# Rewritten feature path of the CIN tower: embeddings split on GpSimd into three bf16 parts, bf16 transpose and selection matmuls on TensorE, re-phased pipeline and PSUM bank plan

A Trainium2 kernel in raw Bass, reviewed for correctness before it was run.

## The reference

~~~python
import numpy as np
import jax
import jax.numpy as jnp
def _softmax(x, axis=-1):
    return jax.nn.softmax(x, axis=axis)
def _gelu(x):
    return jax.nn.gelu(x, approximate=True)
def _silu(x):
    return jax.nn.silu(x)
def _sigmoid(x):
    return jax.nn.sigmoid(x)
def _layernorm(x, axis=-1, eps=1e-05):
    m = jnp.mean(x, axis=axis, keepdims=True)
    v = jnp.var(x, axis=axis, keepdims=True)
    return (x - m) / jnp.sqrt(v + eps)
def _scatter_add(tgt, idx, src, axis=0):
    return tgt.at[idx].add(src)
def _segment_sum(src, seg, n):
    return jax.ops.segment_sum(src, seg, n)
kernel_name = 'mk_dlrm_tower_d1_rec_r8_c673d0'
def setup_inputs(seed: int=0):
    np.random.seed(seed)
    _w = jnp.asarray
    def _rec_inputs():
        import jax
        import jax.numpy as jnp
        _tk = jax.random.key(seed)
        dense_ctx = jax.random.normal(jax.random.fold_in(_tk, 190), (1024, 16), jnp.float32)
        ids = jnp.stack([jax.random.randint(jax.random.fold_in(_tk, 200 + f), (1024,), 0, v, jnp.int32) for f, v in enumerate([1250, 125000, 1000, 1000, 1250, 1000, 1250, 1000, 1250, 1250, 1250, 12500, 125000, 1250, 1250, 1000, 12500, 1250, 1250, 125000, 1000, 1250, 1000, 12500, 1000, 1000, 1250, 1250, 12500, 1000, 1000, 12500])], axis=1)
        tbl_0 = 0.05 * jax.random.normal(jax.random.fold_in(_tk, 500 + 0), (1250, 64), jnp.float32)
        tbl_1 = 0.05 * jax.random.normal(jax.random.fold_in(_tk, 500 + 1), (125000, 64), jnp.float32)
        tbl_2 = 0.05 * jax.random.normal(jax.random.fold_in(_tk, 500 + 2), (1000, 64), jnp.float32)
        tbl_3 = 0.05 * jax.random.normal(jax.random.fold_in(_tk, 500 + 3), (1000, 64), jnp.float32)
        tbl_4 = 0.05 * jax.random.normal(jax.random.fold_in(_tk, 500 + 4), (1250, 64), jnp.float32)
        tbl_5 = 0.05 * jax.random.normal(jax.random.fold_in(_tk, 500 + 5), (1000, 64), jnp.float32)
        tbl_6 = 0.05 * jax.random.normal(jax.random.fold_in(_tk, 500 + 6), (1250, 64), jnp.float32)
        tbl_7 = 0.05 * jax.random.normal(jax.random.fold_in(_tk, 500 + 7), (1000, 64), jnp.float32)
        tbl_8 = 0.05 * jax.random.normal(jax.random.fold_in(_tk, 500 + 8), (1250, 64), jnp.float32)
        tbl_9 = 0.05 * jax.random.normal(jax.random.fold_in(_tk, 500 + 9), (1250, 64), jnp.float32)
        tbl_10 = 0.05 * jax.random.normal(jax.random.fold_in(_tk, 500 + 10), (1250, 64), jnp.float32)
        tbl_11 = 0.05 * jax.random.normal(jax.random.fold_in(_tk, 500 + 11), (12500, 64), jnp.float32)
        tbl_12 = 0.05 * jax.random.normal(jax.random.fold_in(_tk, 500 + 12), (125000, 64), jnp.float32)
        tbl_13 = 0.05 * jax.random.normal(jax.random.fold_in(_tk, 500 + 13), (1250, 64), jnp.float32)
        tbl_14 = 0.05 * jax.random.normal(jax.random.fold_in(_tk, 500 + 14), (1250, 64), jnp.float32)
        tbl_15 = 0.05 * jax.random.normal(jax.random.fold_in(_tk, 500 + 15), (1000, 64), jnp.float32)
        tbl_16 = 0.05 * jax.random.normal(jax.random.fold_in(_tk, 500 + 16), (12500, 64), jnp.float32)
        tbl_17 = 0.05 * jax.random.normal(jax.random.fold_in(_tk, 500 + 17), (1250, 64), jnp.float32)
        tbl_18 = 0.05 * jax.random.normal(jax.random.fold_in(_tk, 500 + 18), (1250, 64), jnp.float32)
        tbl_19 = 0.05 * jax.random.normal(jax.random.fold_in(_tk, 500 + 19), (125000, 64), jnp.float32)
        tbl_20 = 0.05 * jax.random.normal(jax.random.fold_in(_tk, 500 + 20), (1000, 64), jnp.float32)
        tbl_21 = 0.05 * jax.random.normal(jax.random.fold_in(_tk, 500 + 21), (1250, 64), jnp.float32)
        tbl_22 = 0.05 * jax.random.normal(jax.random.fold_in(_tk, 500 + 22), (1000, 64), jnp.float32)
        tbl_23 = 0.05 * jax.random.normal(jax.random.fold_in(_tk, 500 + 23), (12500, 64), jnp.float32)
        tbl_24 = 0.05 * jax.random.normal(jax.random.fold_in(_tk, 500 + 24), (1000, 64), jnp.float32)
        tbl_25 = 0.05 * jax.random.normal(jax.random.fold_in(_tk, 500 + 25), (1000, 64), jnp.float32)
        tbl_26 = 0.05 * jax.random.normal(jax.random.fold_in(_tk, 500 + 26), (1250, 64), jnp.float32)
        tbl_27 = 0.05 * jax.random.normal(jax.random.fold_in(_tk, 500 + 27), (1250, 64), jnp.float32)
        tbl_28 = 0.05 * jax.random.normal(jax.random.fold_in(_tk, 500 + 28), (12500, 64), jnp.float32)
        tbl_29 = 0.05 * jax.random.normal(jax.random.fold_in(_tk, 500 + 29), (1000, 64), jnp.float32)
        tbl_30 = 0.05 * jax.random.normal(jax.random.fold_in(_tk, 500 + 30), (1000, 64), jnp.float32)
        tbl_31 = 0.05 * jax.random.normal(jax.random.fold_in(_tk, 500 + 31), (12500, 64), jnp.float32)
        _rk = jax.random.fold_in(_tk, 7)
        W_top1 = 0.0693375 * jax.random.normal(jax.random.fold_in(_tk, 801), (208, 512), jnp.float32)
        W_top2 = 0.0441942 * jax.random.normal(jax.random.fold_in(_tk, 802), (512, 256), jnp.float32)
        W_top3 = 0.0625 * jax.random.normal(jax.random.fold_in(_tk, 803), (256, 1), jnp.float32)
        b_top1 = jnp.zeros((512,), jnp.float32)
        b_top2 = jnp.zeros((256,), jnp.float32)
        return (dense_ctx, ids, tbl_0, tbl_1, tbl_2, tbl_3, tbl_4, tbl_5, tbl_6, tbl_7, tbl_8, tbl_9, tbl_10, tbl_11, tbl_12, tbl_13, tbl_14, tbl_15, tbl_16, tbl_17, tbl_18, tbl_19, tbl_20, tbl_21, tbl_22, tbl_23, tbl_24, tbl_25, tbl_26, tbl_27, tbl_28, tbl_29, tbl_30, tbl_31, W_top1, b_top1, W_top2, b_top2, W_top3)
    dense_ctx, ids, tbl_0, tbl_1, tbl_2, tbl_3, tbl_4, tbl_5, tbl_6, tbl_7, tbl_8, tbl_9, tbl_10, tbl_11, tbl_12, tbl_13, tbl_14, tbl_15, tbl_16, tbl_17, tbl_18, tbl_19, tbl_20, tbl_21, tbl_22, tbl_23, tbl_24, tbl_25, tbl_26, tbl_27, tbl_28, tbl_29, tbl_30, tbl_31, W_top1, b_top1, W_top2, b_top2, W_top3 = _rec_inputs()
    def _L0_rec_setup():
        import jax, jax.numpy as jnp
        import numpy as np
        B, F, D = (256, 32, 64)
        LAYER_SIZE = (128, 128)
        def _cin_layer(h, x0, W, b):
            bsz, H, d = h.shape
            M = x0.shape[1]
            z = jnp.einsum('bhd,bmd->bhmd', h, x0).reshape(bsz, H * M, d)
            out = jnp.einsum('bcd,oc->bod', z, W) + b[None, :, None]
            return jax.nn.relu(out)
        key = jax.random.key(seed)
        k1, k2, k3 = jax.random.split(key, 3)
        inputs = jax.random.normal(k1, (B, F, D), dtype=jnp.float32)
        W0 = jax.random.normal(k2, (LAYER_SIZE[0], F * F), dtype=jnp.float32) * 0.03
        b0 = jnp.zeros((LAYER_SIZE[0],), dtype=jnp.float32)
        W1 = jax.random.normal(k3, (LAYER_SIZE[1], LAYER_SIZE[0] // 2 * F), dtype=jnp.float32) * 0.03
        b1 = jnp.zeros((LAYER_SIZE[1],), dtype=jnp.float32)
        return {'inputs': inputs, 'W0': W0, 'b0': b0, 'W1': W1, 'b1': b1}
    _L0_rec_all = _L0_rec_setup()
    _L0_rec_in = {k: v for k, v in _L0_rec_all.items() if k in ('W0', 'b0', 'W1', 'b1')}
    del _L0_rec_all
    return {'dense_ctx': dense_ctx, 'ids': ids, 'tbl_0': tbl_0, 'tbl_1': tbl_1, 'tbl_2': tbl_2, 'tbl_3': tbl_3, 'tbl_4': tbl_4, 'tbl_5': tbl_5, 'tbl_6': tbl_6, 'tbl_7': tbl_7, 'tbl_8': tbl_8, 'tbl_9': tbl_9, 'tbl_10': tbl_10, 'tbl_11': tbl_11, 'tbl_12': tbl_12, 'tbl_13': tbl_13, 'tbl_14': tbl_14, 'tbl_15': tbl_15, 'tbl_16': tbl_16, 'tbl_17': tbl_17, 'tbl_18': tbl_18, 'tbl_19': tbl_19, 'tbl_20': tbl_20, 'tbl_21': tbl_21, 'tbl_22': tbl_22, 'tbl_23': tbl_23, 'tbl_24': tbl_24, 'tbl_25': tbl_25, 'tbl_26': tbl_26, 'tbl_27': tbl_27, 'tbl_28': tbl_28, 'tbl_29': tbl_29, 'tbl_30': tbl_30, 'tbl_31': tbl_31, 'W_top1': W_top1, 'b_top1': b_top1, 'W_top2': W_top2, 'b_top2': b_top2, 'W_top3': W_top3, 'L0_rec_W0': _L0_rec_in['W0'], 'L0_rec_b0': _L0_rec_in['b0'], 'L0_rec_W1': _L0_rec_in['W1'], 'L0_rec_b1': _L0_rec_in['b1']}
def reference(dense_ctx, ids, tbl_0, tbl_1, tbl_2, tbl_3, tbl_4, tbl_5, tbl_6, tbl_7, tbl_8, tbl_9, tbl_10, tbl_11, tbl_12, tbl_13, tbl_14, tbl_15, tbl_16, tbl_17, tbl_18, tbl_19, tbl_20, tbl_21, tbl_22, tbl_23, tbl_24, tbl_25, tbl_26, tbl_27, tbl_28, tbl_29, tbl_30, tbl_31, W_top1, b_top1, W_top2, b_top2, W_top3, L0_rec_W0, L0_rec_b0, L0_rec_W1, L0_rec_b1):
    import jax
    import jax.numpy as jnp
    def _L0_rec_ref(inputs, W0, b0, W1, b1):
        import jax, jax.numpy as jnp
        import numpy as np
        B, F, D = (256, 32, 64)
        LAYER_SIZE = (128, 128)
        def _cin_layer(h, x0, W, b):
            bsz, H, d = h.shape
            M = x0.shape[1]
            z = jnp.einsum('bhd,bmd->bhmd', h, x0).reshape(bsz, H * M, d)
            out = jnp.einsum('bcd,oc->bod', z, W) + b[None, :, None]
            return jax.nn.relu(out)
        out0 = _cin_layer(inputs, inputs, W0, b0)
        half = LAYER_SIZE[0] // 2
        next_hidden = out0[:, :half, :]
        direct0 = out0[:, half:, :]
        direct1 = _cin_layer(next_hidden, inputs, W1, b1)
        result = jnp.concatenate([direct0, direct1], axis=1)
        return jnp.sum(result, axis=-1)
    e = jnp.stack([tbl_0[ids[:, 0]], tbl_1[ids[:, 1]], tbl_2[ids[:, 2]], tbl_3[ids[:, 3]], tbl_4[ids[:, 4]], tbl_5[ids[:, 5]], tbl_6[ids[:, 6]], tbl_7[ids[:, 7]], tbl_8[ids[:, 8]], tbl_9[ids[:, 9]], tbl_10[ids[:, 10]], tbl_11[ids[:, 11]], tbl_12[ids[:, 12]], tbl_13[ids[:, 13]], tbl_14[ids[:, 14]], tbl_15[ids[:, 15]], tbl_16[ids[:, 16]], tbl_17[ids[:, 17]], tbl_18[ids[:, 18]], tbl_19[ids[:, 19]], tbl_20[ids[:, 20]], tbl_21[ids[:, 21]], tbl_22[ids[:, 22]], tbl_23[ids[:, 23]], tbl_24[ids[:, 24]], tbl_25[ids[:, 25]], tbl_26[ids[:, 26]], tbl_27[ids[:, 27]], tbl_28[ids[:, 28]], tbl_29[ids[:, 29]], tbl_30[ids[:, 30]], tbl_31[ids[:, 31]]], axis=1)
    z = _L0_rec_ref(e, L0_rec_W0, L0_rec_b0, L0_rec_W1, L0_rec_b1)
    z = z.reshape(z.shape[0], -1)
    h = jnp.concatenate([z, dense_ctx], axis=1)
    h = jnp.maximum(h @ W_top1 + b_top1, 0.0)
    h = jnp.maximum(h @ W_top2 + b_top2, 0.0)
    y = h @ W_top3
    return y
_drawn_inputs = setup_inputs
def setup_inputs(seed=0):
    import zlib
    import numpy as np
    out = dict(_drawn_inputs(seed))
    spreads = {'b_top1': (0.0, 2.0),
     'b_top2': (0.0, 2.0),
     'L0_rec_b0': (0.0, 0.1),
     'L0_rec_b1': (0.0, 0.584)}
    factors = {'tbl_0': 8.0,
     'tbl_1': 8.0,
     'tbl_2': 8.0,
     'tbl_3': 8.0,
     'tbl_4': 8.0,
     'tbl_5': 8.0,
     'tbl_6': 8.0,
     'tbl_7': 8.0,
     'tbl_8': 8.0,
     'tbl_9': 8.0,
     'tbl_10': 8.0,
     'tbl_11': 8.0,
     'tbl_12': 8.0,
     'tbl_13': 8.0,
     'tbl_14': 8.0,
     'tbl_15': 8.0,
     'tbl_16': 8.0,
     'tbl_17': 8.0,
     'tbl_18': 8.0,
     'tbl_19': 8.0,
     'tbl_20': 8.0,
     'tbl_21': 8.0,
     'tbl_22': 8.0,
     'tbl_23': 8.0,
     'tbl_24': 8.0,
     'tbl_25': 8.0,
     'tbl_26': 8.0,
     'tbl_27': 8.0,
     'tbl_28': 8.0,
     'tbl_29': 8.0,
     'tbl_30': 8.0,
     'tbl_31': 8.0,
     'L0_rec_W0': 8.0,
     'L0_rec_W1': 7.734,
     'dense_ctx': 8.0}
    for name, (base, spread) in spreads.items():
        noise = np.random.default_rng([zlib.crc32(name.encode()), seed]).standard_normal(out[name].shape)
        drawn = base * np.exp(spread * noise) if base else spread * noise
        out[name] = jnp.asarray(drawn.astype(out[name].dtype))
    for name, factor in factors.items():
        out[name] = (out[name] * factor).astype(out[name].dtype)
    return out
~~~

## The kernel before

This version passed the check below.

~~~python
import numpy as np
import concourse.bass as bass
import concourse.mybir as mybir
from contextlib import ExitStack
def cin_tower_program(nc, ids, ident, w0_fwd, w0_rev, w1, b0, b1, dense, wt1a, wt1b, bt1, wt2, bt2,
                      wt3, tables, y):
    fp32 = mybir.dt.float32
    ALU = mybir.AluOpType
    ACT = mybir.ActivationFunctionType
    AX = mybir.AxisListType
    P = 128
    Q = 32
    F = len(tables)
    D = tables[0].shape[1]
    B = y.shape[0]
    G = B // P
    ND = 4
    N = ND * P
    BPG = D // ND
    T = G * BPG
    NR = F // 4
    RT = NR + 1
    CHUNKS = [(0, 2), (2, 4), (4, 6), (6, 8), (8, 9)]
    NC = len(CHUNKS)
    Z0 = NR // 2 + 1
    Z1 = 2 * NR
    ZH = Z1 // 2
    ZT = Z0 + Z1
    NZ = 7
    SL = 8 * F
    ES = F + 24
    HID = 64
    J1 = wt1a.shape[1] // P
    J2 = wt2.shape[2] // P
    GATHERED = 16 * F
    with ExitStack() as ctx:
        def sb(name, shape, dt=fp32):
            return ctx.enter_context(nc.sbuf_tensor(name, shape, dt))
        def sem(name):
            return ctx.enter_context(nc.semaphore(name))
        ids_sb = sb("ids_sb", [P, G * F], mybir.dt.int32)
        ident_sb = sb("ident_sb", [P, P])
        w0_sb = sb("w0_sb", [P, Z0, P])
        w0r_sb = sb("w0r_sb", [P, Z0 - 2, P])
        w1_sb = sb("w1_sb", [P, Z1, P])
        b0_sb = sb("b0_sb", [P, 1])
        b1_sb = sb("b1_sb", [P, 1])
        wt1a_sb = sb("wt1a_sb", [P, J1 * P])
        wt1b_sb = sb("wt1b_sb", [P, J1 * P])
        bt1_sb = sb("bt1_sb", [P, J1])
        wt2_sb = sb("wt2_sb", [P, J1, J2 * P])
        bt2_sb = sb("bt2_sb", [P, J2])
        wt3_sb = sb("wt3_sb", [P, J2])
        emb = sb("emb", [P, ES, 2, D])
        stage = sb("stage", [P, 2, ND, SL])
        feat = sb("feat", [P, 2, RT, N])
        prod = sb("prod", [P, NZ, N])
        hid = sb("hid", [P, 2, 2, N])
        rel0 = sb("rel0", [P, 2, N])
        rel1 = sb("rel1", [P, 2, N])
        acc0 = sb("acc0", [P, G * N])
        acc1 = sb("acc1", [P, G * N])
        top_a = sb("top_a", [P, B])
        top_b = sb("top_b", [P, B])
        h1 = sb("h1", [P, J1, B])
        h2 = sb("h2", [P, J2, B])
        y_sb = sb("y_sb", [1, B])
        turn = [ctx.enter_context(nc.psum_tensor(f"turn{i}", [P, 2 * N], fp32)) for i in range(2)]
        out0 = [ctx.enter_context(nc.psum_tensor(f"out0_{i}", [P, N], fp32)) for i in range(2)]
        out1 = [ctx.enter_context(nc.psum_tensor(f"out1_{i}", [P, N], fp32)) for i in range(2)]
        banks = [turn[0][:, 0:N], turn[0][:, N:2 * N], turn[1][:, 0:N], turn[1][:, N:2 * N],
                 out0[0][:, :], out0[1][:, :], out1[0][:, :], out1[1][:, :]]
        ids_loaded = sem("ids_loaded")
        gathered = sem("gathered")
        doubled = sem("doubled")
        ident_loaded = sem("ident_loaded")
        w0_loaded = sem("w0_loaded")
        w0_summed = sem("w0_summed")
        w1_loaded = sem("w1_loaded")
        bias_loaded = sem("bias_loaded")
        top_loaded = sem("top_loaded")
        acc_cleared = sem("acc_cleared")
        staged = sem("staged")
        turned = sem("turned")
        feat_ready = sem("feat_ready")
        prod_ready = sem("prod_ready")
        prod_used = sem("prod_used")
        hid_ready = sem("hid_ready")
        rel0_ready = sem("rel0_ready")
        rel1_ready = sem("rel1_ready")
        pooled0 = sem("pooled0")
        pooled1 = sem("pooled1")
        folded = sem("folded")
        top_sum = sem("top_sum")
        top_act = sem("top_act")
        stored = sem("stored")
        def wait(eng, semaphore, value):
            if not isinstance(value, int) or value > 0:
                eng.wait_ge(semaphore, value)
        def products_before(t):
            return Z0 + ZT * t
        def layer0_done(t):
            return products_before(t) - ZH if not (isinstance(t, int) and t == 0) else Z0
        def layer1_done(t):
            return products_before(t + 1) - (Z0 if is_last(t) else 0)
        def steps(eng, step):
            step(0, 0)
            step(1, 1)
            with eng.Fori(1, T // 2 - 1) as pair:
                step(pair * 2, 0)
                step(pair * 2 + 1, 1)
            step(T - 2, 0)
            step(T - 1, 1)
        def is_last(t):
            return isinstance(t, int) and t == T - 1
        block = ctx.enter_context(nc.Block())
        @block.sync
        def _(sp):
            sp.dma_start(ids_sb[:, :], ids).then_inc(ids_loaded, 16)
            sp.dma_start(ident_sb[:, :], ident).then_inc(ident_loaded, 16)
            sp.dma_start(w0_sb[:, :, :], w0_fwd).then_inc(w0_loaded, 16)
            sp.dma_start(w0r_sb[:, :, :], w0_rev).then_inc(w0_loaded, 16)
            sp.dma_start(b0_sb[:, :], b0).then_inc(bias_loaded, 16)
            sp.dma_start(b1_sb[:, :], b1).then_inc(bias_loaded, 16)
            sp.dma_start(w1_sb[:, :, :], w1).then_inc(w1_loaded, 16)
            sp.dma_start(top_a[0:HID, :], dense).then_inc(top_loaded, 16)
            sp.dma_start(wt1a_sb[:, :], wt1a).then_inc(top_loaded, 16)
            sp.dma_start(wt1b_sb[:, :], wt1b).then_inc(top_loaded, 16)
            sp.dma_start(bt1_sb[:, :], bt1).then_inc(top_loaded, 16)
            sp.dma_start(wt2_sb[:, :, :], wt2).then_inc(top_loaded, 16)
            sp.dma_start(bt2_sb[:, :], bt2).then_inc(top_loaded, 16)
            sp.dma_start(wt3_sb[:, :], wt3).then_inc(top_loaded, 16)
            sp.wait_ge(top_act, 2 * J1 + 2 * J2 + 2)
            sp.dma_start(y.rearrange("b a -> a b"), y_sb[:, :]).then_inc(stored, 16)
            sp.wait_ge(stored, 16)
        @block.gpsimd
        def _(pool):
            def gather(g, par):
                for f in range(F):
                    nc.gpsimd.indirect_dma_start(
                        emb[:, f, par, :], None, tables[f],
                        bass.IndirectOffsetOnAxis(ap=ids_sb[:, g * F + f:g * F + f + 1], axis=0)).then_inc(gathered, 16)
                pool.wait_ge(gathered, GATHERED * (g + 1))
                nc.gpsimd.tensor_copy(emb[:, F:ES, par, :], emb[:, 0:ES - F, par, :]).then_inc(doubled, 1)
            pool.wait_ge(ids_loaded, 16)
            gather(0, 0)
            nc.gpsimd.memset(acc0[:, :], 0.0).then_inc(acc_cleared, 1)
            nc.gpsimd.memset(acc1[:, :], 0.0).then_inc(acc_cleared, 1)
            gather(1, 1)
            for g in range(2, G):
                pool.wait_ge(staged, BPG * (g - 1))
                gather(g, g % 2)
        @block.scalar
        def _(act):
            def stage_block(t, par):
                wait(act, doubled, t // BPG + 1)
                wait(act, turned, NC * (t - 1))
                for turn8, lo in ((8, 0), (0, SL // 2)):
                    src = bass.AP(emb, (t & (2 * BPG - 1)) * ND,
                                  [[ES * 2 * D, P], [1, ND], [turn8 * 2 * D, 4], [2 * D, F]])
                    dst = stage[:, par, :, lo:lo + SL // 2].rearrange("p d (c f) -> p d c f", f=F)
                    last = nc.scalar.activation(dst, src, ACT.Copy)
                last.then_inc(staged, 1)
            def copy_chunk(t, par, c):
                lo, hi = CHUNKS[c]
                n = (NC * par + c) % 2
                wait(act, turned, NC * t + c + 1)
                nc.scalar.activation(feat[:, par, lo:hi, :],
                                     turn[n][:, 0:(hi - lo) * N].rearrange("p (r n) -> p r n", n=N),
                                     ACT.Copy).then_inc(feat_ready, 1)
            def relu0(t, par):
                wait(act, prod_used, layer0_done(t))
                for q in (0, 2):
                    last = nc.scalar.activation(hid[Q * q:Q * q + HID, par, 0, :], out0[par][0:HID, :],
                                                ACT.Relu, bias=b0_sb[0:HID, :])
                last.then_inc(hid_ready, 1)
                for q in range(4):
                    h = (q + 1) % 2
                    last = nc.scalar.activation(hid[Q * q:Q * q + Q, par, 1, :], out0[par][Q * h:Q * h + Q, :],
                                                ACT.Relu, bias=b0_sb[Q * h:Q * h + Q, :])
                last.then_inc(hid_ready, 1)
                wait(act, pooled0, t - 1)
                nc.scalar.activation(rel0[HID:P, par, :], out0[par][HID:P, :], ACT.Relu,
                                     bias=b0_sb[HID:P, :]).then_inc(rel0_ready, 1)
            def relu1(t, par):
                wait(act, prod_used, layer1_done(t))
                wait(act, pooled1, t - 1)
                nc.scalar.activation(rel1[:, par, :], out1[par][:, :], ACT.Relu,
                                     bias=b1_sb[:, :]).then_inc(rel1_ready, 1)
            stage_block(0, 0)
            stage_block(1, 1)
            for c in range(NC):
                copy_chunk(0, 0, c)
            act.wait_ge(bias_loaded, 32)
            relu0(0, 0)
            def step(t, par):
                if not is_last(t):
                    wait(act, prod_ready, products_before(t))
                    copy_chunk(t + 1, 1 - par, 0)
                    copy_chunk(t + 1, 1 - par, 1)
                if not (isinstance(t, int) and t == 0):
                    relu1(t - 1, 1 - par)
                if not is_last(t):
                    for c in range(2, NC):
                        copy_chunk(t + 1, 1 - par, c)
                    relu0(t + 1, 1 - par)
                if not (isinstance(t, int) and t >= T - 2):
                    stage_block(t + 2, par)
            steps(act, step)
            relu1(T - 1, 1)
            act.wait_ge(top_loaded, 16 * 7)
            for half in range(2):
                for j in range(J1):
                    act.wait_ge(top_sum, half * J1 + j + 1)
                    nc.scalar.activation(h1[:, j, half * N:half * N + N], banks[half * J1 + j], ACT.Relu,
                                         bias=bt1_sb[:, j:j + 1]).then_inc(top_act, 1)
            for half in range(2):
                for j in range(J2):
                    act.wait_ge(top_sum, 2 * J1 + half * J2 + j + 1)
                    nc.scalar.activation(h2[:, j, half * N:half * N + N], banks[half * J2 + j], ACT.Relu,
                                         bias=bt2_sb[:, j:j + 1]).then_inc(top_act, 1)
            for half in range(2):
                act.wait_ge(top_sum, 2 * J1 + 2 * J2 + half + 1)
                nc.scalar.activation(y_sb[:, half * N:half * N + N], banks[4 + half][0:1, :], ACT.Copy)\
                    .then_inc(top_act, 1)
        @block.vector
        def _(dve):
            def next_slot(n, slot):
                wait(dve, prod_used, n - NZ + 1)
                return prod[:, slot, :]
            def products0(t, par, n, slot):
                for k in range(Z0):
                    wait(dve, feat_ready, NC * t + (k + 1) // 2 + 1)
                    z = next_slot(n + k, (slot + k) % NZ)
                    nc.vector.tensor_tensor(z, feat[:, par, 0, :], feat[:, par, 1 + k, :],
                                            op=ALU.mult).then_inc(prod_ready, 1)
            def products1(t, par, way, n, slot):
                wait(dve, hid_ready, 2 * t + way + 1)
                if way == 0:
                    wait(dve, feat_ready, NC * (t + 1))
                for k in range(NR):
                    z = next_slot(n + k, (slot + k) % NZ)
                    nc.vector.tensor_tensor(z, hid[:, par, way, :], feat[:, par, 1 + k, :],
                                            op=ALU.mult).then_inc(prod_ready, 1)
            def pool0(t, par):
                wait(dve, rel0_ready, t + 1)
                wait(dve, pooled0, t)
                a = acc0[HID:P, bass.ds((t // BPG) * N, N)]
                nc.vector.tensor_tensor(a, a, rel0[HID:P, par, :], op=ALU.add).then_inc(pooled0, 1)
            def pool1(t, par):
                wait(dve, rel1_ready, t + 1)
                wait(dve, pooled1, t)
                a = acc1[:, bass.ds((t // BPG) * N, N)]
                nc.vector.tensor_tensor(a, a, rel1[:, par, :], op=ALU.add).then_inc(pooled1, 1)
            dve.wait_ge(w0_loaded, 32)
            nc.vector.tensor_tensor(w0_sb[:, 1:Z0 - 1, :], w0_sb[:, 1:Z0 - 1, :], w0r_sb[:, :, :], op=ALU.add)\
                .then_inc(w0_summed, 1)
            products0(0, 0, 0, 0)
            dve.wait_ge(acc_cleared, 2)
            def step(t, par):
                n = products_before(t)
                slot = (Z0 + ZT * par) % NZ
                products1(t, par, 0, n, slot)
                pool0(t, par)
                if not is_last(t):
                    products0(t + 1, 1 - par, n + ZH, (slot + ZH) % NZ)
                    n, slot = n + Z0, slot + Z0
                if not (isinstance(t, int) and t == 0):
                    pool1(t - 1, 1 - par)
                products1(t, par, 1, n + ZH, (slot + ZH) % NZ)
            steps(dve, step)
            pool1(T - 1, 1)
            dve.wait_ge(top_loaded, 16 * 7)
            dve.wait_ge(pooled0, T)
            dve.wait_ge(pooled1, T)
            HG = G // 2
            for half in range(2):
                cols = slice(half * HG * N, (half + 1) * HG * N)
                for acc, top, lo in ((acc0, top_a, HID), (acc1, top_b, 0)):
                    nc.vector.tensor_reduce(
                        top[lo:P, half * N:half * N + N].rearrange("p (g b) -> p g b", b=P),
                        acc[lo:P, cols].rearrange("p (g d b) -> p g b d", d=ND, b=P),
                        axis=AX.X, op=ALU.add).then_inc(folded, 1)
        @block.tensor
        def _(pe):
            def turn_chunk(t, par, c):
                lo, hi = CHUNKS[c]
                n = (NC * par + c) % 2
                if c == 0:
                    wait(pe, staged, t + 1)
                wait(pe, feat_ready, NC * t + c - 1)
                for r in range(lo, hi):
                    for d in range(ND):
                        slot = r - 1 if r else SL // 2
                        features = stage[:, par, d, slot:slot + P]
                        at = (r - lo) * N + d * P
                        last = nc.tensor.matmul(turn[n][:, at:at + P], features, ident_sb[:, :],
                                                start=True, stop=True, is_transpose=True)
                last.then_inc(turned, 1)
            def layer0(t, par, n, slot):
                wait(pe, rel0_ready, t - 1)
                for k in range(Z0):
                    wait(pe, prod_ready, n + k + 1)
                    last = nc.tensor.matmul(out0[par][:, :], w0_sb[:, k, :],
                                            prod[:, (slot + k) % NZ, :],
                                            start=(k == 0), stop=(k == Z0 - 1))
                    last.then_inc(prod_used, 1)
            def layer1(t, par, k, n, slot):
                if k == 0:
                    wait(pe, rel1_ready, t - 1)
                wait(pe, prod_ready, n + 1)
                nc.tensor.matmul(out1[par][:, :], w1_sb[:, k, :], prod[:, slot % NZ, :],
                                 start=(k == 0), stop=(k == Z1 - 1)).then_inc(prod_used, 1)
            pe.wait_ge(ident_loaded, 16)
            for c in range(NC):
                turn_chunk(0, 0, c)
            pe.wait_ge(w0_summed, 1)
            layer0(0, 0, 0, 0)
            pe.wait_ge(w1_loaded, 16)
            def step(t, par):
                n = products_before(t)
                slot = (Z0 + ZT * par) % NZ
                for k in range(ZH):
                    if k < NC and not is_last(t):
                        turn_chunk(t + 1, 1 - par, k)
                    layer1(t, par, k, n + k, slot + k)
                if not is_last(t):
                    layer0(t + 1, 1 - par, n + ZH, (slot + ZH) % NZ)
                    n, slot = n + Z0, slot + Z0
                for k in range(ZH, Z1):
                    layer1(t, par, k, n + k, slot + k)
            steps(pe, step)
            pe.wait_ge(top_loaded, 16 * 7)
            pe.wait_ge(rel1_ready, T)
            for half in range(2):
                cols = slice(half * N, half * N + N)
                pe.wait_ge(folded, 2 * half + 2)
                for j in range(J1):
                    bank = banks[half * J1 + j]
                    nc.tensor.matmul(bank, wt1a_sb[:, j * P:j * P + P], top_a[:, cols], start=True, stop=False)
                    nc.tensor.matmul(bank, wt1b_sb[:, j * P:j * P + P], top_b[:, cols], start=False, stop=True)\
                        .then_inc(top_sum, 1)
            for half in range(2):
                cols = slice(half * N, half * N + N)
                pe.wait_ge(top_act, (half + 1) * J1)
                for j in range(J2):
                    for i in range(J1):
                        last = nc.tensor.matmul(banks[half * J2 + j], wt2_sb[:, i, j * P:j * P + P], h1[:, i, cols],
                                                start=(i == 0), stop=(i == J1 - 1))
                    last.then_inc(top_sum, 1)
            for half in range(2):
                cols = slice(half * N, half * N + N)
                pe.wait_ge(top_act, 2 * J1 + (half + 1) * J2)
                for i in range(J2):
                    last = nc.tensor.matmul(banks[4 + half][0:1, :], wt3_sb[:, i:i + 1], h2[:, i, cols],
                                            start=(i == 0), stop=(i == J2 - 1))
                last.then_inc(top_sum, 1)
def kernel(**inputs):
    import concourse.bacc as _bacc
    from concourse.bass_utils import run_bass_kernel_spmd as _run
    P, F = 128, 32
    x = {k: np.asarray(v) for k, v in inputs.items()}
    B = x["ids"].shape[0]
    G = B // P
    f = np.arange(F)
    def partner(k, q):
        return (f + k + 8 * q + 8 * (f + k >= F)) % F
    w0 = x["L0_rec_W0"].reshape(P, F, F)
    fwd = np.zeros((P, 5, P), np.float32)
    rev = np.zeros((P, 3, P), np.float32)
    w1s = x["L0_rec_W1"].reshape(P, 2, F, F)
    w1 = np.zeros((P, 16, P), np.float32)
    for q in range(4):
        rows = slice(F * q, F * q + F)
        for k in range(8):
            if k < 5:
                fwd[rows, k, :] = w0[:, f, partner(k, q)].T
            if 0 < k < 4:
                rev[rows, k - 1, :] = w0[:, partner(k, q), f].T
            for way in range(2):
                w1[rows, way * 8 + k, :] = w1s[:, (q + way) % 2, f, partner(k, q)].T
    wt1 = x["W_top1"]
    nd = x["dense_ctx"].shape[1]
    wt1a = np.zeros((P, wt1.shape[1]), np.float32)
    wt1a[0:nd] = wt1[192:192 + nd]
    wt1a[64:128] = wt1[0:64]
    dense = np.zeros((64, B), np.float32)
    dense[0:nd] = x["dense_ctx"].T
    arrays = {
        "ids": x["ids"].reshape(G, P, F).transpose(1, 0, 2).reshape(P, G * F),
        "ident": np.eye(P, dtype=np.float32),
        "w0_fwd": fwd, "w0_rev": rev, "w1": w1,
        "b0": x["L0_rec_b0"].reshape(P, 1), "b1": x["L0_rec_b1"].reshape(P, 1),
        "dense": dense, "wt1a": wt1a, "wt1b": wt1[64:192],
        "bt1": x["b_top1"].reshape(4, P).T,
        "wt2": x["W_top2"].reshape(4, P, 256).transpose(1, 0, 2),
        "bt2": x["b_top2"].reshape(2, P).T,
        "wt3": x["W_top3"].reshape(2, P).T,
    }
    names = list(arrays)
    for i in range(F):
        arrays[f"tbl_{i}"] = x[f"tbl_{i}"]
    nc = _bacc.Bacc("TRN2", target_bir_lowering=False, num_devices=1)
    aps, feed = {}, {}
    for name, a in arrays.items():
        a = np.ascontiguousarray(a)
        feed[f"in_{name}_dram"] = a
        aps[name] = nc.dram_tensor(f"in_{name}_dram", a.shape, mybir.dt.from_np(a.dtype), kind="ExternalInput").ap()
    y = nc.dram_tensor("out_0_dram", (B, 1), mybir.dt.float32, kind="ExternalOutput").ap()
    cin_tower_program(nc, *[aps[n] for n in names], [aps[f"tbl_{i}"] for i in range(F)], y)
    r = _run(nc, [feed], core_ids=[0])
    return r.results[0]["out_0_dram"]
~~~

## The change

The kernel replaces fp32 PE transposes of a widened, duplicated embedding buffer by cheaper bf16 matmuls. GpSimd splits each fp32 embedding into three bf16 parts that sum back to it. TensorE transposes the 96 part columns once per block against a bf16 identity. It then builds all nine rotated feature rows with 0/1 selection matrices that add the three parts and replicate the rows over the four partition quadrants. `turn_x` takes the bank freed by making `out0` single, and staging runs three blocks ahead.

~~~diff
--- before.py
+++ after.py
@@ -1,11 +1,12 @@
 import numpy as np
 import concourse.bass as bass
 import concourse.mybir as mybir
 from contextlib import ExitStack
-def cin_tower_program(nc, ids, ident, w0_fwd, w0_rev, w1, b0, b1, dense, wt1a, wt1b, bt1, wt2, bt2,
+def cin_tower_program(nc, ids, ident, select, w0_fwd, w0_rev, w1, b0, b1, dense, wt1a, wt1b, bt1, wt2, bt2,
                       wt3, tables, y):
     fp32 = mybir.dt.float32
+    bf16 = mybir.dt.bfloat16
     ALU = mybir.AluOpType
     ACT = mybir.ActivationFunctionType
     AX = mybir.AxisListType
     P = 128
@@ -26,10 +27,13 @@
     Z1 = 2 * NR
     ZH = Z1 // 2
     ZT = Z0 + Z1
     NZ = 7
-    SL = 8 * F
-    ES = F + 24
+    PARTS = 3
+    PF = PARTS * F
+    SPLITS = 4
+    DS = D // SPLITS
+    BPS = DS // ND
     HID = 64
     J1 = wt1a.shape[1] // P
     J2 = wt2.shape[2] // P
     GATHERED = 16 * F
@@ -38,9 +42,10 @@
             return ctx.enter_context(nc.sbuf_tensor(name, shape, dt))
         def sem(name):
             return ctx.enter_context(nc.semaphore(name))
         ids_sb = sb("ids_sb", [P, G * F], mybir.dt.int32)
-        ident_sb = sb("ident_sb", [P, P])
+        ident_sb = sb("ident_sb", [P, P], bf16)
+        select_sb = sb("select_sb", [PF, RT, P], bf16)
         w0_sb = sb("w0_sb", [P, Z0, P])
         w0r_sb = sb("w0r_sb", [P, Z0 - 2, P])
         w1_sb = sb("w1_sb", [P, Z1, P])
         b0_sb = sb("b0_sb", [P, 1])
@@ -50,10 +55,13 @@
         bt1_sb = sb("bt1_sb", [P, J1])
         wt2_sb = sb("wt2_sb", [P, J1, J2 * P])
         bt2_sb = sb("bt2_sb", [P, J2])
         wt3_sb = sb("wt3_sb", [P, J2])
-        emb = sb("emb", [P, ES, 2, D])
-        stage = sb("stage", [P, 2, ND, SL])
+        emb = sb("emb", [P, F, D])
+        rest = sb("rest", [P, DS, F])
+        parts = sb("parts", [P, 2, D, PF], bf16)
+        stage = sb("stage", [P, 2, ND, PF], bf16)
+        turned_x = sb("turned_x", [PF, 2, N], bf16)
         feat = sb("feat", [P, 2, RT, N])
         prod = sb("prod", [P, NZ, N])
         hid = sb("hid", [P, 2, 2, N])
         rel0 = sb("rel0", [P, 2, N])
@@ -65,24 +73,28 @@
         h1 = sb("h1", [P, J1, B])
         h2 = sb("h2", [P, J2, B])
         y_sb = sb("y_sb", [1, B])
         turn = [ctx.enter_context(nc.psum_tensor(f"turn{i}", [P, 2 * N], fp32)) for i in range(2)]
-        out0 = [ctx.enter_context(nc.psum_tensor(f"out0_{i}", [P, N], fp32)) for i in range(2)]
+        turn_x = ctx.enter_context(nc.psum_tensor("turn_x", [P, N], fp32))
+        out0 = ctx.enter_context(nc.psum_tensor("out0", [P, N], fp32))
         out1 = [ctx.enter_context(nc.psum_tensor(f"out1_{i}", [P, N], fp32)) for i in range(2)]
         banks = [turn[0][:, 0:N], turn[0][:, N:2 * N], turn[1][:, 0:N], turn[1][:, N:2 * N],
-                 out0[0][:, :], out0[1][:, :], out1[0][:, :], out1[1][:, :]]
+                 turn_x[:, :], out0[:, :], out1[0][:, :], out1[1][:, :]]
         ids_loaded = sem("ids_loaded")
         gathered = sem("gathered")
-        doubled = sem("doubled")
+        split_step = sem("split_step")
+        split = sem("split")
         ident_loaded = sem("ident_loaded")
         w0_loaded = sem("w0_loaded")
         w0_summed = sem("w0_summed")
         w1_loaded = sem("w1_loaded")
         bias_loaded = sem("bias_loaded")
         top_loaded = sem("top_loaded")
         acc_cleared = sem("acc_cleared")
         staged = sem("staged")
-        turned = sem("turned")
+        x_turned = sem("x_turned")
+        x_copied = sem("x_copied")
+        selected = sem("selected")
         feat_ready = sem("feat_ready")
         prod_ready = sem("prod_ready")
         prod_used = sem("prod_used")
         hid_ready = sem("hid_ready")
@@ -105,20 +117,21 @@
             return products_before(t + 1) - (Z0 if is_last(t) else 0)
         def steps(eng, step):
             step(0, 0)
             step(1, 1)
-            with eng.Fori(1, T // 2 - 1) as pair:
+            with eng.Fori(1, T // 2 - 2) as pair:
                 step(pair * 2, 0)
                 step(pair * 2 + 1, 1)
-            step(T - 2, 0)
-            step(T - 1, 1)
+            for t in range(T - 4, T):
+                step(t, t % 2)
         def is_last(t):
             return isinstance(t, int) and t == T - 1
         block = ctx.enter_context(nc.Block())
         @block.sync
         def _(sp):
             sp.dma_start(ids_sb[:, :], ids).then_inc(ids_loaded, 16)
             sp.dma_start(ident_sb[:, :], ident).then_inc(ident_loaded, 16)
+            sp.dma_start(select_sb[:, :, :], select).then_inc(ident_loaded, 16)
             sp.dma_start(w0_sb[:, :, :], w0_fwd).then_inc(w0_loaded, 16)
             sp.dma_start(w0r_sb[:, :, :], w0_rev).then_inc(w0_loaded, 16)
             sp.dma_start(b0_sb[:, :], b0).then_inc(bias_loaded, 16)
             sp.dma_start(b1_sb[:, :], b1).then_inc(bias_loaded, 16)
@@ -134,64 +147,85 @@
             sp.dma_start(y.rearrange("b a -> a b"), y_sb[:, :]).then_inc(stored, 16)
             sp.wait_ge(stored, 16)
         @block.gpsimd
         def _(pool):
-            def gather(g, par):
+            def gather(g):
                 for f in range(F):
                     nc.gpsimd.indirect_dma_start(
-                        emb[:, f, par, :], None, tables[f],
-                        bass.IndirectOffsetOnAxis(ap=ids_sb[:, g * F + f:g * F + f + 1], axis=0)).then_inc(gathered, 16)
+                        emb[:, f, :], None, tables[f],
+                        bass.IndirectOffsetOnAxis(ap=ids_sb[:, g * F + f:g * F + f + 1], axis=0))\
+                        .then_inc(gathered, 16)
+            def split_rows(g):
                 pool.wait_ge(gathered, GATHERED * (g + 1))
-                nc.gpsimd.tensor_copy(emb[:, F:ES, par, :], emb[:, 0:ES - F, par, :]).then_inc(doubled, 1)
+                if g >= 2:
+                    pool.wait_ge(staged, BPG * (g - 1))
+                for h in range(SPLITS):
+                    n = 3 * (g * SPLITS + h)
+                    x = emb[:, :, h * DS:(h + 1) * DS].rearrange("p f d -> p d f")
+                    p0, p1, p2 = (parts[:, g % 2, h * DS:(h + 1) * DS, F * i:F * i + F] for i in range(PARTS))
+                    nc.gpsimd.tensor_copy(p0, x).then_inc(split_step, 1)
+                    pool.wait_ge(split_step, n + 1)
+                    if g + h > 0:
+                        pool.wait_ge(split, g * SPLITS + h)
+                    nc.gpsimd.tensor_tensor(rest[:, :, :], x, p0, op=ALU.subtract).then_inc(split_step, 1)
+                    pool.wait_ge(split_step, n + 2)
+                    nc.gpsimd.tensor_copy(p1, rest[:, :, :]).then_inc(split_step, 1)
+                    pool.wait_ge(split_step, n + 3)
+                    nc.gpsimd.tensor_tensor(p2, rest[:, :, :], p1, op=ALU.subtract).then_inc(split, 1)
             pool.wait_ge(ids_loaded, 16)
-            gather(0, 0)
-            nc.gpsimd.memset(acc0[:, :], 0.0).then_inc(acc_cleared, 1)
-            nc.gpsimd.memset(acc1[:, :], 0.0).then_inc(acc_cleared, 1)
-            gather(1, 1)
-            for g in range(2, G):
-                pool.wait_ge(staged, BPG * (g - 1))
-                gather(g, g % 2)
+            for g in range(G):
+                if g >= 1:
+                    pool.wait_ge(split, SPLITS * g)
+                gather(g)
+                if g == 0:
+                    nc.gpsimd.memset(acc0[:, :], 0.0).then_inc(acc_cleared, 1)
+                    nc.gpsimd.memset(acc1[:, :], 0.0).then_inc(acc_cleared, 1)
+                split_rows(g)
         @block.scalar
         def _(act):
             def stage_block(t, par):
-                wait(act, doubled, t // BPG + 1)
-                wait(act, turned, NC * (t - 1))
-                for turn8, lo in ((8, 0), (0, SL // 2)):
-                    src = bass.AP(emb, (t & (2 * BPG - 1)) * ND,
-                                  [[ES * 2 * D, P], [1, ND], [turn8 * 2 * D, 4], [2 * D, F]])
-                    dst = stage[:, par, :, lo:lo + SL // 2].rearrange("p d (c f) -> p d c f", f=F)
-                    last = nc.scalar.activation(dst, src, ACT.Copy)
-                last.then_inc(staged, 1)
+                wait(act, split, t // BPS + 1)
+                wait(act, x_turned, t - 1)
+                src = bass.AP(parts, (t & (2 * BPG - 1)) * (ND * PF), [[2 * D * PF, P], [1, ND * PF]])
+                nc.scalar.activation(stage[:, par, :, :].rearrange("p d s -> p (d s)"), src, ACT.Copy)\
+                    .then_inc(staged, 1)
+            def copy_x(t, par):
+                wait(act, x_turned, t + 1)
+                wait(act, selected, NC * (t - 1))
+                nc.scalar.activation(turned_x[:, par, :], turn_x[0:PF, :], ACT.Copy).then_inc(x_copied, 1)
             def copy_chunk(t, par, c):
                 lo, hi = CHUNKS[c]
                 n = (NC * par + c) % 2
-                wait(act, turned, NC * t + c + 1)
+                wait(act, selected, NC * t + c + 1)
                 nc.scalar.activation(feat[:, par, lo:hi, :],
                                      turn[n][:, 0:(hi - lo) * N].rearrange("p (r n) -> p r n", n=N),
                                      ACT.Copy).then_inc(feat_ready, 1)
             def relu0(t, par):
                 wait(act, prod_used, layer0_done(t))
                 for q in (0, 2):
-                    last = nc.scalar.activation(hid[Q * q:Q * q + HID, par, 0, :], out0[par][0:HID, :],
+                    last = nc.scalar.activation(hid[Q * q:Q * q + HID, par, 0, :], out0[0:HID, :],
                                                 ACT.Relu, bias=b0_sb[0:HID, :])
                 last.then_inc(hid_ready, 1)
                 for q in range(4):
                     h = (q + 1) % 2
-                    last = nc.scalar.activation(hid[Q * q:Q * q + Q, par, 1, :], out0[par][Q * h:Q * h + Q, :],
+                    last = nc.scalar.activation(hid[Q * q:Q * q + Q, par, 1, :], out0[Q * h:Q * h + Q, :],
                                                 ACT.Relu, bias=b0_sb[Q * h:Q * h + Q, :])
                 last.then_inc(hid_ready, 1)
                 wait(act, pooled0, t - 1)
-                nc.scalar.activation(rel0[HID:P, par, :], out0[par][HID:P, :], ACT.Relu,
+                nc.scalar.activation(rel0[HID:P, par, :], out0[HID:P, :], ACT.Relu,
                                      bias=b0_sb[HID:P, :]).then_inc(rel0_ready, 1)
             def relu1(t, par):
                 wait(act, prod_used, layer1_done(t))
                 wait(act, pooled1, t - 1)
                 nc.scalar.activation(rel1[:, par, :], out1[par][:, :], ACT.Relu,
                                      bias=b1_sb[:, :]).then_inc(rel1_ready, 1)
             stage_block(0, 0)
             stage_block(1, 1)
+            copy_x(0, 0)
+            copy_x(1, 1)
             for c in range(NC):
                 copy_chunk(0, 0, c)
+            stage_block(2, 0)
             act.wait_ge(bias_loaded, 32)
             relu0(0, 0)
             def step(t, par):
                 if not is_last(t):
@@ -204,9 +238,11 @@
                     for c in range(2, NC):
                         copy_chunk(t + 1, 1 - par, c)
                     relu0(t + 1, 1 - par)
                 if not (isinstance(t, int) and t >= T - 2):
-                    stage_block(t + 2, par)
+                    copy_x(t + 2, par)
+                if not (isinstance(t, int) and t >= T - 3):
+                    stage_block(t + 3, 1 - par)
             steps(act, step)
             relu1(T - 1, 1)
             act.wait_ge(top_loaded, 16 * 7)
             for half in range(2):
@@ -282,27 +318,30 @@
                         acc[lo:P, cols].rearrange("p (g d b) -> p g b d", d=ND, b=P),
                         axis=AX.X, op=ALU.add).then_inc(folded, 1)
         @block.tensor
         def _(pe):
-            def turn_chunk(t, par, c):
+            def turn_parts(t, par):
+                wait(pe, staged, t + 1)
+                wait(pe, x_copied, t)
+                for d in range(ND):
+                    last = nc.tensor.matmul(turn_x[0:PF, d * P:d * P + P], stage[:, par, d, :], ident_sb[:, :],
+                                            start=True, stop=True)
+                last.then_inc(x_turned, 1)
+            def select_chunk(t, par, c):
                 lo, hi = CHUNKS[c]
                 n = (NC * par + c) % 2
                 if c == 0:
-                    wait(pe, staged, t + 1)
+                    wait(pe, x_copied, t + 1)
                 wait(pe, feat_ready, NC * t + c - 1)
                 for r in range(lo, hi):
-                    for d in range(ND):
-                        slot = r - 1 if r else SL // 2
-                        features = stage[:, par, d, slot:slot + P]
-                        at = (r - lo) * N + d * P
-                        last = nc.tensor.matmul(turn[n][:, at:at + P], features, ident_sb[:, :],
-                                                start=True, stop=True, is_transpose=True)
-                last.then_inc(turned, 1)
+                    last = nc.tensor.matmul(turn[n][:, (r - lo) * N:(r - lo) * N + N], select_sb[:, r, :],
+                                            turned_x[:, par, :], start=True, stop=True)
+                last.then_inc(selected, 1)
             def layer0(t, par, n, slot):
-                wait(pe, rel0_ready, t - 1)
+                wait(pe, rel0_ready, t)
                 for k in range(Z0):
                     wait(pe, prod_ready, n + k + 1)
-                    last = nc.tensor.matmul(out0[par][:, :], w0_sb[:, k, :],
+                    last = nc.tensor.matmul(out0[:, :], w0_sb[:, k, :],
                                             prod[:, (slot + k) % NZ, :],
                                             start=(k == 0), stop=(k == Z0 - 1))
                     last.then_inc(prod_used, 1)
             def layer1(t, par, k, n, slot):
@@ -310,24 +349,28 @@
                     wait(pe, rel1_ready, t - 1)
                 wait(pe, prod_ready, n + 1)
                 nc.tensor.matmul(out1[par][:, :], w1_sb[:, k, :], prod[:, slot % NZ, :],
                                  start=(k == 0), stop=(k == Z1 - 1)).then_inc(prod_used, 1)
-            pe.wait_ge(ident_loaded, 16)
+            pe.wait_ge(ident_loaded, 32)
+            turn_parts(0, 0)
+            turn_parts(1, 1)
             for c in range(NC):
-                turn_chunk(0, 0, c)
+                select_chunk(0, 0, c)
             pe.wait_ge(w0_summed, 1)
             layer0(0, 0, 0, 0)
             pe.wait_ge(w1_loaded, 16)
             def step(t, par):
                 n = products_before(t)
                 slot = (Z0 + ZT * par) % NZ
                 for k in range(ZH):
                     if k < NC and not is_last(t):
-                        turn_chunk(t + 1, 1 - par, k)
+                        select_chunk(t + 1, 1 - par, k)
                     layer1(t, par, k, n + k, slot + k)
                 if not is_last(t):
                     layer0(t + 1, 1 - par, n + ZH, (slot + ZH) % NZ)
                     n, slot = n + Z0, slot + Z0
+                if not (isinstance(t, int) and t >= T - 2):
+                    turn_parts(t + 2, par)
                 for k in range(ZH, Z1):
                     layer1(t, par, k, n + k, slot + k)
             steps(pe, step)
             pe.wait_ge(top_loaded, 16 * 7)
@@ -356,16 +399,23 @@
                                             start=(i == 0), stop=(i == J2 - 1))
                 last.then_inc(top_sum, 1)
 def kernel(**inputs):
     import concourse.bacc as _bacc
+    from ml_dtypes import bfloat16 as bf16
     from concourse.bass_utils import run_bass_kernel_spmd as _run
     P, F = 128, 32
     x = {k: np.asarray(v) for k, v in inputs.items()}
     B = x["ids"].shape[0]
     G = B // P
     f = np.arange(F)
     def partner(k, q):
-        return (f + k + 8 * q + 8 * (f + k >= F)) % F
+        return (f + k + 8 * q) % F
+    select = np.zeros((3, F, 9, P), bf16)
+    for q in range(4):
+        select[:, f, 0, F * q + f] = 1
+        for k in range(8):
+            select[:, partner(k, q), 1 + k, F * q + f] = 1
+    select = select.reshape(3 * F, 9, P)
     w0 = x["L0_rec_W0"].reshape(P, F, F)
     fwd = np.zeros((P, 5, P), np.float32)
     rev = np.zeros((P, 3, P), np.float32)
     w1s = x["L0_rec_W1"].reshape(P, 2, F, F)
@@ -387,9 +437,9 @@
     dense = np.zeros((64, B), np.float32)
     dense[0:nd] = x["dense_ctx"].T
     arrays = {
         "ids": x["ids"].reshape(G, P, F).transpose(1, 0, 2).reshape(P, G * F),
-        "ident": np.eye(P, dtype=np.float32),
+        "ident": np.eye(P, dtype=bf16), "select": select,
         "w0_fwd": fwd, "w0_rev": rev, "w1": w1,
         "b0": x["L0_rec_b0"].reshape(P, 1), "b1": x["L0_rec_b1"].reshape(P, 1),
         "dense": dense, "wt1a": wt1a, "wt1b": wt1[64:192],
         "bt1": x["b_top1"].reshape(4, P).T,
~~~

## The check

The check is the build for the chip, then a run in the instruction-level simulator with its race detector on. The run must end, and the outputs must be finite and agree with the reference within bounds. The ways it can end:

A. it passes
B. a data race: two accesses to the same memory (SBUF, PSUM or DRAM) that nothing orders, a PSUM bank conflict among them
C. a semaphore race: a wait that different increments can meet, or an increment or clear that is not ordered with a wait and can change what the wait sees
D. deadlock or hang: instructions wait on each other for ever, whether the build finds the cycle, the simulator stops, or the run times out
E. NaN or inf turns up in an output or on the way
F. wrong values: finite, but they differ from the reference by more than the check allows
G. a read of memory that was never written or still holds another tile's data, or an access out of bounds
H. the build refuses the kernel: no space, an operand or instruction that the hardware rules do not allow, or a check of the builder such as low-precision accumulation
I. the chip stops the program with an error

## The review, before the run

Constants: G=8, T=128, BPG=16, NC=5, PF=96, SPLITS=4, DS=16, BPS=4, Z0=5, ZH=8, ZT=21.

**GpSimd split.** `split_step` gains 3 per split, so `n = 3 * (g * SPLITS + h)` matches the waits n+1, n+2 and n+3. Each dependent Pool instruction waits for its producer, as the Trainium skill's GPSIMD Engine Reference requires for data crossing Q7 cores.
- `rest` is rewritten only after `pool.wait_ge(split, g * SPLITS + h)`, which covers the previous final subtract.
- `emb` is now single. `gather(g)` waits `split >= 4g`, and both readers of `emb` were already awaited through `split_step`.
- `parts` has two halves. Group g overwrites the half of g-2 after `staged >= 16*(g-1)`, which is exactly the last block of g-2.
- While split h's last subtract is in flight, the next `p0` copy writes the next 16-d range, so the two are disjoint.

**`parts` to `stage`.** Block t lies in split t//4, and the wait is `t // BPS + 1`. The offset `(t & 31) * 384` is correct, since 16 blocks × 4 × 96 is one half. `stage[par]` is reused after `x_turned >= t-1`, meaning `turn_parts(t-2)` is done.

**`turn_x` and `turned_x`.** `turn_parts(t)` waits `x_copied >= t`, so the single bank has been read. `copy_x(t)` waits `x_turned >= t+1` and `selected >= 5*(t-1)`, so the chunks of t-2 no longer read that slot. `select_chunk` waits `x_copied >= t+1` at c == 0. The four `start=True` matmuls in one bank use disjoint columns and none accumulates later; clearing the bits leaves data in place (the Trainium skill, PSUM page).

**Single `out0`.** `layer0(t)` now waits `rel0_ready >= t`. That increment is on the last ACT read of `out0` for t-1. ACT reads after `prod_used >= 5+21t-8`; for t=1 that is 18 = 5+8+5.

**Progress.** PE step t needs `staged >= t+3` and `x_copied >= t+2`, both produced at the end of ACT step t-1 (the prologue for t=0). That ACT work needs `turn_parts(t+1)` in PE step t-1. `relu0(t)` finishes in ACT step t-1 before PE's `layer0(t+1)` needs it. GpSimd waits only on blocks two groups back. No cycle found.

**Loop edges.** `Fori(1, 62)` covers steps 2 to 123, and the static tail covers 124 to 127. Staging stops after t=124 (block 127). `copy_x` and `turn_parts` both stop after t=125, so the counts match. `prod_used` ends at 2688 = `layer1_done(127)`.

**Tail.** `banks[4]` and `banks[5]` become `turn_x` and `out0`. Their last ACT reads precede `relu1(T-1)`, and PE waits `rel1_ready >= T`.

**Layout.** Select row i*32+f matches the column order of `parts`. Offsets k+8q with k=0..4, plus the reversed weights for k=1..3, cover all 32 differences once. Layer 1's k=0..7 covers every difference for both halves. `fwd`, `rev` and `w1` use the same new `partner`. The `names` order matches the new signature.

**Space.** SBUF totals about 200,000 bytes per partition against about 213,000 usable. PSUM is 4+1+1+2 = 8 banks.

**Numerics.** 24 significand bits fit in three 8-bit parts. Both subtractions are exact, a matmul by identity returns bf16 values exactly, and selection restores fp32 to rounding. Products and weights stay fp32.

**Uninitialised reads.** Before the tail, only 96 partitions of `select_sb`, `turned_x` and `turn_x` are read, and all are written first.

**Least trust.** The mixed-dtype GpSimd instructions, such as `tensor_tensor(p2, rest[:, :, :], p1, op=ALU.subtract)` (fp32 minus bf16 into bf16), and the matmuls with 96 rows or 96 output partitions, rest on builder acceptance. Nothing in the stated rules forbids them. The reuse chain through single `out0` and `turn_x` comes next, and its counts close.

Chances: A 90%, B 2%, C 1%, D 2%, E 0.5%, F 1.5%, G 0.5%, H 2%, I 0.5%.

Forecast: A

## The result

The version passed the check.

## An earlier try

An earlier version of this change deadlocked:

~~~text
DeadlockException: Deadlock detected!
simulate(): machine quiescent with 39 timeline(s) still parked — deadlock:
  core 0 I-1333: parked on SemWait { wait: SyncWait { sync_type: semaphore, id: 103, ant_name: Some("split"), wait_mode: sem_ge_reg, wait_value: None, wait_reg: Some("Activation_tmp_1330") }, receive_overhead_ns: 4 }
  core 0 I-1816: parked on SemWait { wait: SyncWait { sync_type: semaphore, id: 115, ant_name: Some("feat_ready"), wait_mode: sem_ge_imm, wait_value: Some(636), wait_reg: None }, receive_overhead_ns: 11 }
  core 0 I-2338: parked on DeviceAcquire { device: Engine { engine: PE, component: WAIT_STAGE }, role: OTHER, parts: DeviceParts { mask: 65535, mode: 0 } }
  core 0 I-2338: parked on SemWait { wait: SyncWait { sync_type: semaphore, id: 115, ant_name: Some("feat_ready"), wait_mode: sem_ge_imm, wait_value: Some(636), wait_reg: None }, receive_overhead_ns: 29 }
  core 0 I-2339: parked on DeviceAcquire { device: Engine { engine: PE, component: WAIT_STAGE }, role: OTHER, parts: DeviceParts { mask: 65535, mode: 0 } }
  core 0 I-2341: parked on DeviceAcquire { device: Engine { engine: PE, component: WAIT_STAGE }, role: OTHER, parts: DeviceParts { mask: 65535, mode: 0 } }
[cut]
~~~

From that version to this one:

~~~diff
--- before.py
+++ after.py
@@ -118,11 +118,11 @@
         def steps(eng, step):
             step(0, 0)
             step(1, 1)
-            with eng.Fori(1, T // 2 - 1) as pair:
+            with eng.Fori(1, T // 2 - 2) as pair:
                 step(pair * 2, 0)
                 step(pair * 2 + 1, 1)
-            step(T - 2, 0)
-            step(T - 1, 1)
+            for t in range(T - 4, T):
+                step(t, t % 2)
         def is_last(t):
             return isinstance(t, int) and t == T - 1
         block = ctx.enter_context(nc.Block())
~~~

## Why

The decided point is the end of the loop. An earlier version differed from this one only in `steps`, and it deadlocked.

The guard on staging is `if not (isinstance(t, int) and t >= T - 3):`. It can only act when `t` is a Python integer. Inside `Fori` the step number is symbolic, so the guard always lets `stage_block(t + 3, 1 - par)` through.

With `Fori(1, T // 2 - 1)` the loop ran pairs 1 to 62, which are steps 2 to 125. T is 128, so the loop's last step, t = 125, emitted `stage_block(128, ...)`. Its first line is `wait(act, split, t // BPS + 1)`, that is 128 // 4 + 1 = 33. GpSimd gives `split` only 8 groups × 4 = 32 increments. The log shows a wait on `split` with a register value (`Activation_tmp_1330`), which fits a wait inside the loop; the value 33 is counted from the code and is not printed.

In the scalar engine's order, this wait closes step 125. The copies of block 127 stand after it, in step 126. Before parking, that engine had copied blocks 0 to 126, so `feat_ready` stood at 635.

The vector engine's `products0(127, ...)` needs 5·127 + 0 + 1 = 636. The tensor engine's `select_chunk(127, 1, 2)` needs 5·127 + 2 − 1 = 636. The log shows two instructions parked on exactly that value. Both wait for the scalar engine, which waits for an increment that nobody makes. It is not a cycle.

Now the loop is `Fori(1, T // 2 - 2)`, steps 2 to 123, and `for t in range(T - 4, T)` emits 124 to 127 with integers. Step 124 stages block 127, and the guard stops 125 and later. The guards at `T - 2` on `copy_x` and `turn_parts` were already safe, because 126 was a static step in both versions.

The other risky places rest on counts in the code.

- Single `turn_x`: `wait(pe, x_copied, t)` holds back `turn_parts(t)` until the copy of block t−1 is complete. With the bound one lower, `turn_parts(1)` could overwrite the bank while block 0 is still being copied; later blocks are also held by the `x_copied` wait of the `select_chunk` that precedes them on the tensor engine (not run).
- Single `out0`: `wait(pe, rel0_ready, t)` replaces `t - 1`. The increment sits on the last read of `out0` in `relu0(t - 1)`. The old bound was right for two banks; with it, the order here would rest on other waits, such as the `feat_ready` waits of the `select_chunk` calls that precede `layer0(t)` on the tensor engine, and that of the vector engine, whose `pool0(t - 1)` waits for `rel0_ready` to reach t before it makes the products that `layer0(t)` waits for (not run).
- `turned_x`: `wait(act, selected, NC * (t - 1))` ends all five chunks of block t−2 before their half is rewritten.
- `stage`: `wait(act, x_turned, t - 1)` ends the transposes of block t−2.
- `parts`: for g ≥ 2, `pool.wait_ge(staged, BPG * (g - 1))` means every block of group g−2 has been staged before its half is reused.
- `emb` and `rest`: `pool.wait_ge(split, SPLITS * g)` protects the next gather, and `pool.wait_ge(split, g * SPLITS + h)` protects the next subtraction into `rest`.
- Values: 24 significand bits fit three bf16 parts. Transposing by identity keeps each part, and the selection matmul adds them back in fp32. `select`, the weights and `partner` all use the same rotation, `(f + k + 8 * q) % F`.

The pass shows that the build, the race detector and the output bounds accepted all of this. It does not show how large the numerical margin was, nor which of the orderings above would fail first if weakened.

## On a chip

The pass leaves open whether the chip's GpSimd rounds and mixes fp32 and bf16 as the simulator does in `tensor_tensor(p2, rest[:, :, :], p1, op=ALU.subtract)`, and whether its timing exposes anything. The Trainium skill's GPSIMD Engine Reference says ordinary elementwise work there is computed in fp32, but nothing shown covers the bf16 output rounding or a run of this kernel on a chip.

## The review in hindsight

The forecast was right. The step that decided it is in the paragraph on loop edges: "`Fori(1, 62)` covers steps 2 to 123, and the static tail covers 124 to 127. Staging stops after t=124 (block 127)." That is exactly where the earlier version deadlocked, and the review closed it with the right numbers.

The account is short in one respect. It does not say why the tail had to grow from two steps to four: `isinstance(t, int)` makes the guard inactive inside the loop, and the staging distance of three puts its first skipped step at 125. Working out the old bound would have given a wait of 33 against 32 increments.

The place given least trust was the mixed-dtype GpSimd arithmetic and the 96-row matmuls. The build accepted them. The only failure on record for this change lay in the loop bound.

One sentence is loose: "GpSimd waits only on blocks two groups back" leaves out the engine's waits on `ids_loaded`, `gathered`, `split_step` and `split`. Those waits are met by the sync engine's load of `ids_sb` and by GpSimd's own gathers and instructions, so the conclusion stands.

## What to carry to other kernels

When a software pipeline looks further ahead, check every guard that tests for a Python integer: inside a runtime loop the step is symbolic and the guard does nothing. The static tail must begin no later than the first step that a guard has to skip, rounded down to the loop's unroll. Put the loop's last step into each lookahead wait and compare it with the total number of increments; here 33 against 32 hung the scalar engine and the engines that wait for it.
